# A change to a kernel

A Trainium2 kernel in Tile for eight cores. Each change is traced through the code before it is run; then its result is given, and at the end why.

## The inputs

From the reference program:

~~~python
kernel_name = 'mk_conv_preact_d1_conv_nchw64_01a86f'
~~~

The reference program's inputs, by name, type and shape, before any split over the cores:

~~~text
x: bfloat16 [2048, 64, 16, 16]
L0_conv_w_up: bfloat16 [64, 64, 4, 4]
L0_conv_b_up: bfloat16 [64]
L0_conv_w_left: bfloat16 [64, 64, 4, 4]
L0_conv_b_left: bfloat16 [64]
L0_conv_w_right: bfloat16 [64, 64, 4, 4]
L0_conv_b_right: bfloat16 [64]
~~~

## The kernel

This version passes the check below.

~~~python
import numpy as np
import concourse.bass as bass
from concourse import mybir
from concourse.libnrt import PhysicalAddress, logical_to_physical_core_id, get_dma_mask_from_physical
F32 = mybir.dt.float32
BF16 = mybir.dt.bfloat16
ACT = mybir.ActivationFunctionType
OP = mybir.AluOpType
ET = mybir.EngineType
N_ARMS = 128
ROUNDS = [2, 2, 4] + [8] * 15
SLOTS = 4
PER = 128
PF = 3
TAPS = {
    "up": [(0, 0), (0, 1), (1, 1), (2, 1), (2, 2)],
    "left": [(1, 1), (2, 0), (2, 1), (2, 2), (3, 1)],
    "right": [(1, 1), (2, 1), (2, 2), (2, 3), (3, 3)],
}
CONVS = ["up", "left", "right"]
ORG = {"up": (0, 0), "left": (1, 0), "right": (1, 1)}
ADDS = {
    "up": [(2, 0, 3, 2, 1, 6), (3, 0, 2, 2, 1, 6), (1, 1, 2, 6, 3, 3)],
    "left": [(2, 0, 2, 2, 1, 6), (3, 1, 2, 2, 1, 6), (1, 1, 2, 5, 2, 4), (0, 1, 2, 7, 4, 2)],
    "right": [(2, 0, 2, 2, 1, 6), (3, 0, 2, 2, 1, 6), (1, 0, 2, 5, 3, 4), (0, 1, 2, 7, 3, 2), (4, 7, 1, 0, 0, 1)],
}
WRAPS = [
    (6 * 18 + 0, 6 * 18 + 12, 37, 4),
    (6 * 18 + 13, 6 * 18 + 1, 37, 4),
    (7 * 18 + 13, 7 * 18 + 1, 74, 2),
    (1 * 18 + 5, 13 * 18 + 5, 20, 4),
    (1 * 18 + 3, 13 * 18 + 15, 17, 4),
    (14 * 18 + 16, 2 * 18 + 4, 17, 4),
    (14 * 18 + 5, 2 * 18 + 5, 20, 4),
    (4 * 18 + 10, 16 * 18 + 10, 1, 1),
    (14 * 18 + 6, 2 * 18 + 6, 1, 1),
    (4 * 18 + 1, 16 * 18 + 13, 1, 1),
    (14 * 18 + 15, 2 * 18 + 3, 1, 1),
]
def input_shard_spec():
    return {}
def view(ap, off, dims):
    return bass.AP(ap.tensor, ap.offset + off, [ap.ap[0], *dims])
class Arm:
    def __init__(self, arm):
        self.rank = arm.logical % 8
        base = arm.logical - self.rank
        phys = [logical_to_physical_core_id(base + q, arm.node_id_4) for q in range(8)]
        masks = [get_dma_mask_from_physical(phys[q], phys[0]) for q in range(8)]
        root = PhysicalAddress.from_phys(phys[0], node_id=arm.node_id_4)
        self.to_root = dict(pid=root.pnc, routing_id=root.rid, dma_engine_mask=masks[self.rank])
        self.incs = [bin(m).count("1") for m in masks]
def relay(k):
    return 1 + k % 7
def kernel(tc, ins, outs):
    nc = tc.nc
    x, out = ins["x"], outs[0]
    xv = x[:, :, :, :].rearrange("(r j b) c h w -> r (b c) j (h w)", b=2, r=8)
    ov = out[:, :, :, :].rearrange("(r j b) c h w -> r (b c) j (h w)", b=2, r=8)
    import ml_dtypes
    eye = nc.inline_tensor(np.eye(64, dtype=ml_dtypes.bfloat16), name="eye")
    gm = np.kron(np.eye(64), np.ones((2, 2))).astype(np.float32) / 4
    gmat = nc.inline_tensor(gm, name="gmat")
    R = len(ROUNDS)
    offs = [sum(ROUNDS[:k]) for k in range(R)]
    at = [slice(o, o + p) for o, p in zip(offs, ROUNDS)]
    with (
        tc.sbuf_pool(name="const", bufs=1) as cp,
        tc.sbuf_pool(name="xp", bufs=7) as xp,
        tc.sbuf_pool(name="rl", bufs=2) as lp,
        tc.sbuf_pool(name="recv", bufs=SLOTS) as rp,
        tc.sbuf_pool(name="small", bufs=4) as sp,
        tc.psum_pool(name="ps", bufs=2) as pp,
        tc.psum_pool(name="pst", bufs=1) as pt,
    ):
        wsb = cp.tile([64, 3, 2, 1024], BF16, name="wsb")
        bsb = cp.tile([1, 3, 2, 64], BF16, name="bsb")
        eyesb = cp.tile([64, 64], BF16, name="eyesb")
        gsb = cp.tile([128, 128], F32, name="gsb")
        wl = cp.tile([128, 3, 5, 128], BF16, name="wl")
        ones = cp.tile([1, 512], BF16, name="ones")
        warm = cp.tile([1, 1], F32, name="warm")
        ys = [cp.tile([128, 8, 18, 18], BF16, name=f"y{i}") for i in range(4)]
        xts = [xp.tile([128, 8, 256], BF16, name="xt") for _ in range(PF)]
        nc.vector.memset(warm[:], 1.0)
        nc.scalar.activation(out=warm[:], in_=warm[:], func=ACT.Sqrt)
        rls = {PF: lp.tile([128, 8, 256], BF16, name="rl")}
        for arm in tc.SwitchCoreId([ET.SP], n=N_ARMS):
            r = arm.logical % 8
            for k in range(PF):
                nc.sync.dma_start(out=xts[k][:, : ROUNDS[k]], in_=xv[r][:, at[k]])
            if r == relay(PF):
                nc.sync.dma_start(out=rls[PF][:, : ROUNDS[PF]], in_=xv[0][:, at[PF]])
        nc.gpsimd.dma_start(out=gsb[:], in_=gmat[:])
        nc.scalar.dma_start(out=eyesb[:], in_=eye[:])
        for v, n in enumerate(CONVS):
            wd = ins["L0_conv_w_" + n][:, :, :, :].rearrange("o c h w -> o (c h w)")
            nc.scalar.dma_start(
                out=wsb[:, v], in_=bass.AP(wd.tensor, wd.offset, [wd.ap[0], [0, 2], wd.ap[1]])
            )
        for v, n in enumerate(CONVS):
            bd = ins["L0_conv_b_" + n][:]
            nc.gpsimd.dma_start(out=bsb[:, v], in_=bass.AP(bd.tensor, bd.offset, [[0, 1], [0, 2], bd.ap[0]]))
        nc.gpsimd.memset(wl[0:64, :, :, 64:128], 0.0)
        nc.gpsimd.memset(wl[64:128, :, :, 0:64], 0.0)
        nc.vector.memset(ones[:], 1.0)
        for i, y in enumerate(ys):
            eng = nc.vector if i == 0 else nc.gpsimd
            eng.memset(view(y[:], 0, [[324, 8], [17 * 18, 2], [1, 18]]), 0.0)
            eng.memset(view(y[:], 0, [[324, 8], [18, 18], [17, 2]]), 0.0)
        for v in range(3):
            wps = pp.tile([128, 5, 64], BF16, name="wps", tag=f"cv{v}")
            for t, (a, b) in enumerate(TAPS[CONVS[v]]):
                src = view(wsb[:], v * 2048 + a * 4 + b, [[16, 128]])
                nc.tensor.transpose(wps[:, t], src, eyesb[:])
            nc.scalar.copy(wl[0:64, v, :, 0:64], wps[0:64])
            nc.vector.tensor_copy(wl[64:128, v, :, 64:128], wps[64:128])
        for k, P in enumerate(ROUNDS):
            xt = xts[k]
            y = ys[k % 4]
            st = sp.tile([128, 8, 6], F32, name="st")
            for j in range(P):
                nc.vector.bn_stats(out=st[:, j], in_=xt[:, j])
            sq = sp.tile([128, 8, 2], F32, name="sq")
            mean2 = view(st[:], 1, [[6, P], [3, 2]])
            m2 = view(st[:], 2, [[6, P], [3, 2]])
            nc.vector.tensor_tensor(out=sq[:, :P], in0=mean2, in1=mean2, op=OP.mult)
            nc.vector.scalar_tensor_tensor(out=m2, in0=m2, scalar=1.0 / 128, in1=sq[:, :P], op0=OP.mult, op1=OP.add)
            sps = pt.tile([128, 8, 2], F32, name="sps")
            nc.tensor.matmul(sps[:, :P], gsb[:], st[:, :P, 1:3], start=True, stop=False)
            nc.tensor.matmul(sps[:, :P], gsb[:], st[:, :P, 4:6], start=False, stop=True)
            mv = sp.tile([128, 2, 8], F32, name="mv")
            nc.vector.tensor_copy(mv[:, :, :P], sps[:, :P].rearrange("p j s -> p s j"))
            var = sp.tile([128, 8], F32, name="var")
            rstd = sp.tile([128, 8], F32, name="rstd")
            nmr = sp.tile([128, 8], F32, name="nmr")
            mean, e2 = mv[:, 0, :P], mv[:, 1, :P]
            nc.vector.scalar_tensor_tensor(out=var[:, :P], in0=mean, scalar=-1.0, in1=mean, op0=OP.mult, op1=OP.mult)
            nc.vector.tensor_tensor(out=var[:, :P], in0=var[:, :P], in1=e2, op=OP.add)
            nc.vector.tensor_scalar(out=var[:, :P], in0=var[:, :P], scalar1=0.0, scalar2=1e-5, op0=OP.max, op1=OP.add)
            nc.scalar.activation(out=var[:, :P], in_=var[:, :P], func=ACT.Sqrt)
            nc.vector.reciprocal(rstd[:, :P], var[:, :P])
            nc.vector.scalar_tensor_tensor(
                out=nmr[:, :P], in0=mean, scalar=-1.0, in1=rstd[:, :P], op0=OP.mult, op1=OP.mult
            )
            for j in range(P):
                nc.scalar.activation(
                    out=y[:, j, 1:17, 1:17],
                    in_=xt[:, j].rearrange("p (h w) -> p h w", h=16),
                    func=ACT.Identity,
                    bias=nmr[:, j : j + 1],
                    scale=rstd[:, j : j + 1],
                )
            for d, s, step, n in WRAPS:
                nc.scalar.copy(view(y[:], d, [[324, P], [step, n]]), view(y[:], s, [[324, P], [step, n]]))
            for v, n in enumerate(CONVS):
                ps = pp.tile([128, 8, 8, 8], F32, name="cps", tag=f"cv{v}")
                nc.tensor.matmul(
                    ps[:, :P], bsb[:, v].rearrange("a b o -> a (b o)"), ones[:, : P * 64], start=True, stop=False
                )
                for t, (a, b) in enumerate(TAPS[n]):
                    rhs = view(y[:], a * 18 + b, [[324, P], [36, 8], [2, 8]])
                    nc.tensor.matmul(ps[:, :P], wl[:, v, t], rhs, start=False, stop=t == 4)
                r0, c0 = ORG[n]
                for i, j, rows, di, dj, w in ADDS[n]:
                    pin = view(ps[:], i * 8 + j, [[64, P], [di * 8 + dj, rows], [1, w]])
                    xio = view(
                        xt[:], (2 * i + r0) * 16 + 2 * j + c0, [[256, P], [di * 32 + dj * 2, rows], [2, w]]
                    )
                    nc.vector.tensor_tensor(out=xio, in0=xio, in1=pin, op=OP.add)
            recv = rp.tile([128, 7, 8 * 256], BF16, name="recv")
            f = k + PF
            shared = [recv[:]]
            if f < R:
                xts.append(xp.tile([128, 8, 256], BF16, name="xt"))
                shared.append(xts[f][:])
            if f + 1 < R:
                rls[f + 1] = lp.tile([128, 8, 256], BF16, name="rl")
            with tc.collective(
                replica_groups=[list(range(8))], shared_outs=shared, sems=2, alternate_barrier_sems=True
            ) as cc:
                for arm in tc.SwitchCoreId([ET.Pool, ET.SP], n=N_ARMS):
                    me = Arm(arm)
                    r = me.rank
                    if r:
                        cc.remote_dma(
                            recv[:, r - 1, : P * 256],
                            xt[:, :P].rearrange("p j f -> p (j f)"),
                            remote_sem=cc.sems[0],
                            **me.to_root,
                        )
                        if f < R and r == relay(f):
                            cc.remote_dma(
                                xts[f][:, : ROUNDS[f]].rearrange("p j f -> p (j f)"),
                                rls[f][:, : ROUNDS[f]].rearrange("p j f -> p (j f)"),
                                remote_sem=cc.sems[1],
                                **me.to_root,
                            )
                        if f < R:
                            nc.sync.dma_start(out=xts[f][:, : ROUNDS[f]], in_=xv[r][:, at[f]])
                        if f + 1 < R and r == relay(f + 1):
                            nc.sync.dma_start(out=rls[f + 1][:, : ROUNDS[f + 1]], in_=xv[0][:, at[f + 1]])
                    else:
                        cc.wait_entry_barrier(synchronizes=shared)
                        cc.wait_inc(cc.sems[0], sum(me.incs[1:]), acquire=[recv[:]])
                        if f < R:
                            cc.wait_inc(cc.sems[1], me.incs[relay(f)], acquire=[xts[f][:]])
                        nc.sync.dma_start(out=ov[0][:, at[k]], in_=xt[:, :P])
                        for q in range(1, 8):
                            nc.sync.dma_start(
                                out=ov[q][:, at[k]],
                                in_=recv[:, q - 1, : P * 256].rearrange("p (j f) -> p j f", f=256),
                            )
~~~

## The check

Each version is built for the chip and then run in the instruction-level simulator with its race detector on. The run must end, and the outputs must be finite and agree with the reference within bounds. A version can fail by a data race, a semaphore race, a deadlock, NaN or inf, wrong values, a read of memory that it has not written, or a refusal by the build. The simulator fills memory that was never written with NaN and refuses most reads of bytes that still belong to an earlier tile. Tile gives a tile its slot at its first write; tiles of one tag take their slots in the order in which the code first writes them, while other ready work may be reordered; a deadlock over slots is found when the kernel is built.

## Change 1, to the kernel above

~~~diff
--- before.py
+++ after.py
@@ -8,10 +8,14 @@
 OP = mybir.AluOpType
 ET = mybir.EngineType
 N_ARMS = 128
-ROUNDS = [2, 2, 4] + [8] * 15
+ROUNDS = [2, 4, 3] + [8] * 16
+OWN = 10
 SLOTS = 4
-PER = 128
-PF = 3
+STREAMS = 3
+PF = OWN
+PER = sum(ROUNDS)
+PER0 = sum(ROUNDS[:OWN])
+assert 7 * PER + PER0 == 1024
 TAPS = {
     "up": [(0, 0), (0, 1), (1, 1), (2, 1), (2, 2)],
     "left": [(1, 1), (2, 0), (2, 1), (2, 2), (3, 1)],
@@ -50,74 +54,76 @@
         root = PhysicalAddress.from_phys(phys[0], node_id=arm.node_id_4)
         self.to_root = dict(pid=root.pnc, routing_id=root.rid, dma_engine_mask=masks[self.rank])
         self.incs = [bin(m).count("1") for m in masks]
-def relay(k):
-    return 1 + k % 7
 def kernel(tc, ins, outs):
     nc = tc.nc
     x, out = ins["x"], outs[0]
-    xv = x[:, :, :, :].rearrange("(r j b) c h w -> r (b c) j (h w)", b=2, r=8)
-    ov = out[:, :, :, :].rearrange("(r j b) c h w -> r (b c) j (h w)", b=2, r=8)
+    xv = x[:, :, :, :].rearrange("(j b) c h w -> (b c) j (h w)", b=2)
+    ov = out[:, :, :, :].rearrange("(j b) c h w -> (b c) j (h w)", b=2)
     import ml_dtypes
     eye = nc.inline_tensor(np.eye(64, dtype=ml_dtypes.bfloat16), name="eye")
     gm = np.kron(np.eye(64), np.ones((2, 2))).astype(np.float32) / 4
     gmat = nc.inline_tensor(gm, name="gmat")
     R = len(ROUNDS)
     offs = [sum(ROUNDS[:k]) for k in range(R)]
-    at = [slice(o, o + p) for o, p in zip(offs, ROUNDS)]
+    def at(r, k):
+        o = (PER0 + (r - 1) * PER if r else 0) + offs[k]
+        return slice(o, o + ROUNDS[k])
     with (
         tc.sbuf_pool(name="const", bufs=1) as cp,
-        tc.sbuf_pool(name="xp", bufs=7) as xp,
-        tc.sbuf_pool(name="rl", bufs=2) as lp,
+        tc.sbuf_pool(name="xp", bufs=10) as xp,
         tc.sbuf_pool(name="recv", bufs=SLOTS) as rp,
         tc.sbuf_pool(name="small", bufs=4) as sp,
         tc.psum_pool(name="ps", bufs=2) as pp,
         tc.psum_pool(name="pst", bufs=1) as pt,
     ):
-        wsb = cp.tile([64, 3, 2, 1024], BF16, name="wsb")
+        scratch = rp.tile([128, 7, 2048], BF16, name="recv")
+        wsb = scratch[0:64, :3, :]
         bsb = cp.tile([1, 3, 2, 64], BF16, name="bsb")
         eyesb = cp.tile([64, 64], BF16, name="eyesb")
         gsb = cp.tile([128, 128], F32, name="gsb")
         wl = cp.tile([128, 3, 5, 128], BF16, name="wl")
         ones = cp.tile([1, 512], BF16, name="ones")
         warm = cp.tile([1, 1], F32, name="warm")
-        ys = [cp.tile([128, 8, 18, 18], BF16, name=f"y{i}") for i in range(4)]
-        xts = [xp.tile([128, 8, 256], BF16, name="xt") for _ in range(PF)]
-        nc.vector.memset(warm[:], 1.0)
-        nc.scalar.activation(out=warm[:], in_=warm[:], func=ACT.Sqrt)
-        rls = {PF: lp.tile([128, 8, 256], BF16, name="rl")}
+        ys = [cp.tile([128, 8, 18, 18], BF16, name=f"y{i}") for i in range(3)]
+        def new_xt(k):
+            if ROUNDS[k] == 8:
+                return xp.tile([128, 8, 256], BF16, name="xt")
+            return cp.tile([128, ROUNDS[k], 256], BF16, name=f"xt{k}")
+        xts = [new_xt(k) for k in range(PF)]
+        nc.scalar.dma_start(out=eyesb[:], in_=eye[:])
         for arm in tc.SwitchCoreId([ET.SP], n=N_ARMS):
             r = arm.logical % 8
             for k in range(PF):
-                nc.sync.dma_start(out=xts[k][:, : ROUNDS[k]], in_=xv[r][:, at[k]])
-            if r == relay(PF):
-                nc.sync.dma_start(out=rls[PF][:, : ROUNDS[PF]], in_=xv[0][:, at[PF]])
-        nc.gpsimd.dma_start(out=gsb[:], in_=gmat[:])
-        nc.scalar.dma_start(out=eyesb[:], in_=eye[:])
+                nc.sync.dma_start(out=xts[k][:, : ROUNDS[k]], in_=xv[:, at(r, k)])
         for v, n in enumerate(CONVS):
             wd = ins["L0_conv_w_" + n][:, :, :, :].rearrange("o c h w -> o (c h w)")
             nc.scalar.dma_start(
-                out=wsb[:, v], in_=bass.AP(wd.tensor, wd.offset, [wd.ap[0], [0, 2], wd.ap[1]])
+                out=wsb[:, v].rearrange("o (b f) -> o b f", b=2),
+                in_=bass.AP(wd.tensor, wd.offset, [wd.ap[0], [0, 2], wd.ap[1]]),
             )
+        nc.gpsimd.dma_start(out=gsb[:], in_=gmat[:])
         for v, n in enumerate(CONVS):
             bd = ins["L0_conv_b_" + n][:]
             nc.gpsimd.dma_start(out=bsb[:, v], in_=bass.AP(bd.tensor, bd.offset, [[0, 1], [0, 2], bd.ap[0]]))
-        nc.gpsimd.memset(wl[0:64, :, :, 64:128], 0.0)
-        nc.gpsimd.memset(wl[64:128, :, :, 0:64], 0.0)
+        nc.vector.memset(warm[:], 1.0)
+        nc.scalar.activation(out=warm[:], in_=warm[:], func=ACT.Sqrt)
+        nc.vector.memset(wl[0:64, :, :, 64:128], 0.0)
+        nc.vector.memset(wl[64:128, :, :, 0:64], 0.0)
         nc.vector.memset(ones[:], 1.0)
         for i, y in enumerate(ys):
             eng = nc.vector if i == 0 else nc.gpsimd
             eng.memset(view(y[:], 0, [[324, 8], [17 * 18, 2], [1, 18]]), 0.0)
             eng.memset(view(y[:], 0, [[324, 8], [18, 18], [17, 2]]), 0.0)
-        for v in range(3):
-            wps = pp.tile([128, 5, 64], BF16, name="wps", tag=f"cv{v}")
-            for t, (a, b) in enumerate(TAPS[CONVS[v]]):
-                src = view(wsb[:], v * 2048 + a * 4 + b, [[16, 128]])
-                nc.tensor.transpose(wps[:, t], src, eyesb[:])
-            nc.scalar.copy(wl[0:64, v, :, 0:64], wps[0:64])
-            nc.vector.tensor_copy(wl[64:128, v, :, 64:128], wps[64:128])
-        for k, P in enumerate(ROUNDS):
-            xt = xts[k]
-            y = ys[k % 4]
+        def weights():
+            for v in range(3):
+                wps = pp.tile([128, 5, 64], BF16, name="wps", tag=f"cv{v}")
+                for t, (a, b) in enumerate(TAPS[CONVS[v]]):
+                    src = view(wsb, v * 2048 + a * 4 + b, [[16, 128]])
+                    nc.tensor.transpose(wps[:, t], src, eyesb[:])
+                nc.scalar.copy(wl[0:64, v, :, 0:64], wps[0:64])
+                nc.vector.tensor_copy(wl[64:128, v, :, 64:128], wps[64:128])
+        def stats(k):
+            P, xt = ROUNDS[k], xts[k]
             st = sp.tile([128, 8, 6], F32, name="st")
             for j in range(P):
                 nc.vector.bn_stats(out=st[:, j], in_=xt[:, j])
@@ -143,6 +149,9 @@
             nc.vector.scalar_tensor_tensor(
                 out=nmr[:, :P], in0=mean, scalar=-1.0, in1=rstd[:, :P], op0=OP.mult, op1=OP.mult
             )
+            return rstd, nmr
+        def normalize(k, rstd, nmr):
+            P, xt, y = ROUNDS[k], xts[k], ys[k % 3]
             for j in range(P):
                 nc.scalar.activation(
                     out=y[:, j, 1:17, 1:17],
@@ -153,6 +162,8 @@
                 )
             for d, s, step, n in WRAPS:
                 nc.scalar.copy(view(y[:], d, [[324, P], [step, n]]), view(y[:], s, [[324, P], [step, n]]))
+        def convs(k):
+            P, xt, y = ROUNDS[k], xts[k], ys[k % 3]
             for v, n in enumerate(CONVS):
                 ps = pp.tile([128, 8, 8, 8], F32, name="cps", tag=f"cv{v}")
                 nc.tensor.matmul(
@@ -168,16 +179,17 @@
                         xt[:], (2 * i + r0) * 16 + 2 * j + c0, [[256, P], [di * 32 + dj * 2, rows], [2, w]]
                     )
                     nc.vector.tensor_tensor(out=xio, in0=xio, in1=pin, op=OP.add)
-            recv = rp.tile([128, 7, 8 * 256], BF16, name="recv")
-            f = k + PF
-            shared = [recv[:]]
+        def exchange(k):
+            P, xt, f = ROUNDS[k], xts[k], k + PF
+            recv = rp.tile([128, 7, 2048], BF16, name="recv")
             if f < R:
-                xts.append(xp.tile([128, 8, 256], BF16, name="xt"))
-                shared.append(xts[f][:])
-            if f + 1 < R:
-                rls[f + 1] = lp.tile([128, 8, 256], BF16, name="rl")
+                xts.append(new_xt(f))
             with tc.collective(
-                replica_groups=[list(range(8))], shared_outs=shared, sems=2, alternate_barrier_sems=True
+                replica_groups=[list(range(8))],
+                shared_outs=[recv[:]],
+                sems=1,
+                alternate_barrier_sems=True,
+                stream=f"s{k % STREAMS}",
             ) as cc:
                 for arm in tc.SwitchCoreId([ET.Pool, ET.SP], n=N_ARMS):
                     me = Arm(arm)
@@ -189,25 +201,25 @@
                             remote_sem=cc.sems[0],
                             **me.to_root,
                         )
-                        if f < R and r == relay(f):
-                            cc.remote_dma(
-                                xts[f][:, : ROUNDS[f]].rearrange("p j f -> p (j f)"),
-                                rls[f][:, : ROUNDS[f]].rearrange("p j f -> p (j f)"),
-                                remote_sem=cc.sems[1],
-                                **me.to_root,
-                            )
                         if f < R:
-                            nc.sync.dma_start(out=xts[f][:, : ROUNDS[f]], in_=xv[r][:, at[f]])
-                        if f + 1 < R and r == relay(f + 1):
-                            nc.sync.dma_start(out=rls[f + 1][:, : ROUNDS[f + 1]], in_=xv[0][:, at[f + 1]])
+                            nc.sync.dma_start(out=xts[f][:, : ROUNDS[f]], in_=xv[:, at(r, f)])
                     else:
-                        cc.wait_entry_barrier(synchronizes=shared)
+                        cc.wait_entry_barrier(synchronizes=[recv[:]])
                         cc.wait_inc(cc.sems[0], sum(me.incs[1:]), acquire=[recv[:]])
-                        if f < R:
-                            cc.wait_inc(cc.sems[1], me.incs[relay(f)], acquire=[xts[f][:]])
-                        nc.sync.dma_start(out=ov[0][:, at[k]], in_=xt[:, :P])
+                        if k < OWN and k < 2:
+                            nc.sync.dma_start(out=ov[:, at(0, k)], in_=xt[:, :P])
                         for q in range(1, 8):
                             nc.sync.dma_start(
-                                out=ov[q][:, at[k]],
+                                out=ov[:, at(q, k)],
                                 in_=recv[:, q - 1, : P * 256].rearrange("p (j f) -> p j f", f=256),
                             )
+                        if k < OWN and k >= 2:
+                            nc.sync.dma_start(out=ov[:, at(0, k)], in_=xt[:, :P])
+        with tc.manual_schedule(engines={ET.PE, ET.DVE, ET.Activation}):
+            weights()
+            normalize(0, *stats(0))
+            for k in range(R):
+                if k + 1 < R:
+                    normalize(k + 1, *stats(k + 1))
+                convs(k)
+                exchange(k)
~~~

### Trace

1. Hunks in order.
 - Constants: `ROUNDS = [2, 4, 3] + [8] * 16`, `OWN = 10`, `PF = OWN`, `STREAMS = 3`, and an assert over `PER` and `PER0`.
 - `relay` removed. `xv`/`ov` lose their rank dimension. `at(r, k)` becomes a function.
 - Pools: `xp` goes from 7 to 10 buffers, `rl` is removed, and `wsb` becomes a slice of a tile named "recv".
 - `ys` goes from 4 to 3. `new_xt` puts rounds of 8 in `xp` and short rounds in `cp`.
 - Initial loads: ten rounds per core. The `wl` memsets move to VectorE. `gsb` and `warm` are reordered.
 - Body split into `weights`, `stats`, `normalize`, `convs` and `exchange`.
 - Collective: one semaphore, only `recv` shared, three streams. The relay DMA and its wait are removed. The root stores its own rounds only for `k < OWN`.
 - Driver: `manual_schedule` for PE, DVE and Activation, with normalization one round ahead.

2. Counts. `PER` = 2+4+3+128 = 137 and R = 19. `PER0` = 9+7*8 = 65. 7*137+65 = 1024, so the assert holds. The old layout had 8*128 = 1024 pairs as well. `at(1, 0)` starts at 65, and `at(7, 18)` ends at 65+6*137+137 = 1024. Root rows 0..64 come from k = 0..9. Output rows are covered once.

3. SBUF space, bytes per partition.
 - `recv` 4*28672 = 114688 and `xp` 10*4096 = 40960.
 - `ys` 3*5184 = 15552, and `xt0..2` 1024+2048+1536 = 4608.
 - `wl` 3840, and the other constants about 2.4 KiB.
 - `small` about 1.7 KiB.
 - The sum is near 184000, and the Trainium skill gives about 208 KiB usable on trn2, so space is not the problem. This needs `scratch` to share the "recv" tag. `ys`, in a one-buffer pool, already relies on the name acting as the tag.

4. `wsb` as a slice. `scratch[0:64, :3, :]` has rows of 2048 elements per v. `wsb[:, v].rearrange("o (b f) -> o b f", b=2)` is [64, 2, 1024], as before. `view(wsb, v * 2048 + a * 4 + b, [[16, 128]])` ends at offset 15+16*127 = 2047 within v. Its writers are the three weight DMAs, and `weights()` reads them under the same tile.

5. "recv" slots. `scratch` takes one, exchanges 0, 1 and 2 take the other three, and exchange 3 needs the slot of `scratch`. Its last readers are the transposes in `weights()`, first in the PE order. Exchange 3 can have it. The entry barrier on `recv[:]` covers the remote writers.

6. Driver order with three `ys`. `normalize(k+1)` writes `ys[(k+1) % 3]`, last read by `convs(k-2)`, which is two trips earlier in program order. At k = 2, y0 was read by `convs(0)`. There is no cycle among the compute engines here. Borders are zeroed once, and WRAPS rewrites the same places each round.

7. PSUM. Tags `cv0..2` with 2 buffers use 6 banks, plus `sps` 1, so 7 of 8. The `cps` tile is 8*64*4 = 2048 bytes, one bank. One `start=True` per group holds.

8. `xp` slots by hand. Rounds 0, 1 and 2 live in `cp`. `xts[3]`..`xts[9]` are first written in the initial loads, which uses 7 of 10. `exchange(k)` writes `xts[k + 10]`: exchange 0 takes the eighth slot (round 10), exchange 1 the ninth (11), exchange 2 the tenth (12). Exchange 3 writes `xts[13]`, the eleventh tile. Which slot is free then?

9. The oldest tile is `xts[3]`. Its accesses are the load, `stats(3)`, `normalize(3)`, the adds in `convs(3)`, and in exchange 3 both the source of `cc.remote_dma(recv[:, r - 1, ...], xt[:, :P]...)` and the root's `ov[:, at(0, k)]` store. So its last accesses lie inside the very switch whose arms contain `nc.sync.dma_start(out=xts[f][:, : ROUNDS[f]], in_=xv[:, at(r, f)])`. `xts[4]`..`xts[12]` are read by later exchanges and cannot be free earlier.

10. Could the slot be handed over inside the arm, since `remote_dma` stands before the load? A tile's release depends on all its accessors. The arms are all traced: the arm for r = 1 writes `xts[13]`, while the arms for r = 2..7 and for later cores, root arms included, still read `xts[3]`. A conditional block is scheduled as one unit, so the release cannot be placed before the write in the first such arm. The write needs the release, and the release needs the later arms of the same block. That is a cycle over a slot.

11. Comparison with the old counts: 7 buffers and PF 3. Exchange 4 wrote tile 7 and needed tile 0, last read in exchange 0. There was a gap of four whole exchanges. In the new version the gap is 0, because the three short rounds moved to `cp` while 7+3 = 10 tiles fill the pool.

12. A second place: who writes `xts[10]` on the root? The old root received it by the relay `remote_dma` and waited on `cc.sems[1]`; both are removed, and the new load sits under `if r:`. Yet `stats(10)` runs on every core. On the root, `xts[10]`, `xts[11]` and `xts[12]` would occupy slots never written, so `bn_stats` would read NaN fill there. From round 13 on, it would read bytes of earlier tiles. The root does not store rounds from 10 up, so output rows would not show it, but the reads still happen. This is a run-time fault, met only if the build finishes.

13. Semaphores. Only `cc.sems[0]` remains, with wait value `sum(me.incs[1:])` and one `remote_dma` per r of 1..7, so the sum matches. Whether the three stream names need further ordering is not in the printed lines.

14. Ranking. Two faults stand. The slot cycle at exchange 3 lies in the build: the eleventh "xt" tile needs a slot whose tile is still read in the same block. The unwritten `xts[10]` on the root is certain in a run, but comes after. The forecast is a deadlock over `xp` slots at build. If the builder did resolve that hand-over, the root's read of unwritten memory would follow.

Verdict before the run: it deadlocks (chance of passing: 6 in 100).

### Result

The version deadlocked.

~~~text
concourse.bass_interp.DeadlockException: Deadlock detected!
Tile xt_2959 (needed by I-2962, BassTileSwitchBlock from kernel.py::194) is waiting for a slot of tag 'xt' (without tag= or offset=, a tile's tag is its name) of pool 'xp' (bufs=10); all of that tag's slots are held by xt_125, xt_126, xt_127, xt_128, xt_129, xt_130, xt_131, xt_1562, xt_2021, xt_2490.
If the tiles on a line above must be live at the same time, raise bufs= for their tag or give some of them another tag.
Core 0, ins I-3429, BassTileSwitchBlock from kernel.py::194 deadlocked waiting for instruction I-3314, InstDMACopy from kernel.py::205 to start in instruction I-3429
Core 0, ins I-3429, BassTileSwitchBlock from kernel.py::194 deadlocked waiting for instruction I-3012, InstDMACopy from kernel.py::205 to start in instruction I-3429
Core 0, ins I-3429, BassTileSwitchBlock from kernel.py::
~~~

## Trying a fix

Steps 8 to 10 found it: ten named xt tiles hold bufs=10, and xt_2959, the eleventh, is needed by switch I-2962, which still reads the oldest. The message is cut. An eleventh slot breaks the cycle; step 12's unwritten root tiles need a load in the root arm.

~~~diff
--- before.py
+++ after.py
@@ -71,5 +71,5 @@
     with (
         tc.sbuf_pool(name="const", bufs=1) as cp,
-        tc.sbuf_pool(name="xp", bufs=10) as xp,
+        tc.sbuf_pool(name="xp", bufs=11) as xp,
         tc.sbuf_pool(name="recv", bufs=SLOTS) as rp,
         tc.sbuf_pool(name="small", bufs=4) as sp,
@@ -205,4 +205,6 @@
                             nc.sync.dma_start(out=xts[f][:, : ROUNDS[f]], in_=xv[:, at(r, f)])
                     else:
+                        if f < R:
+                            nc.sync.dma_start(out=xts[f][:, : ROUNDS[f]], in_=xv[:, at(r, f)])
                         cc.wait_entry_barrier(synchronizes=[recv[:]])
                         cc.wait_inc(cc.sems[0], sum(me.incs[1:]), acquire=[recv[:]])
~~~

With 11 slots, exchange 4 reuses the slot of xts[3], whose last reads lie in exchange 3, a finished block. Space rises by 4096 bytes to about 188000, below 208 KiB. On the root, at(0, f) covers rows 65 to 136, valid and finite, and those rounds are never stored. The remaining risk is in the semaphore ordering of the three streams. Chance of passing: 68 in 100.

The patched version passed the check.

The run confirms that an eleventh slot ends the deadlock and that the three streams pass the check; the patched version was not run on a chip. The patch cures the fault for the check. It gives up 4096 bytes per partition and adds nine root loads, 72 batch pairs, that the change had spared. The load in the root arm was not tested alone. No other printed place needs mending.

## Why change 1 failed

Tile's scheduling rule decides it: a block is scheduled as one unit, and a tile's release follows every accessor, so a block cannot wait for the slot of a tile that was written before the block and that its own arms still read. Before the change, `bufs=7` with `PF = 3` kept the last reader four exchanges away. With `bufs=11` and `PF = 10` it is one exchange away, outside the block that writes the new tile, and that is enough.

On a chip. The build stops while the instructions are being ordered, so no program exists and nothing reaches a chip.

The trace in hindsight. The forecast was right, by the true cause; steps 8 to 10 decided it. Step 11 is false in "because the three short rounds moved to `cp`": with all rounds in `xp`, round k + 10 would need round k's slot too, already at exchange 0. The zero gap comes from `PF` equal to `bufs`; the move only delays it to exchange 3. Step 12's unwritten `xts[10]` on the root was never reached by a run: the build stopped first, and the patched version loads that tile in the root arm. Step 13 leaves the three streams to unprinted lines; the patched version passed with them.

To carry over. When a prefetch distance or pool size changes, compute which earlier tile's slot each new tile needs and, where that tile was written before the block that first writes the new tile, check that its last access is not inside that block, nor after it unless it can be reordered ahead of the block.
